# Reordering of the transposed-tile schedule in the chunked recurrence across the tensor, scalar and GpSimd queues

A Trainium2 kernel in raw Bass, reviewed for correctness before it was run.

## The reference

~~~python
import numpy as np
import jax
import jax.numpy as jnp
def _softmax(x, axis=-1):
    return jax.nn.softmax(x, axis=axis)
def _gelu(x):
    return jax.nn.gelu(x, approximate=True)
def _silu(x):
    return jax.nn.silu(x)
def _sigmoid(x):
    return jax.nn.sigmoid(x)
def _layernorm(x, axis=-1, eps=1e-05):
    m = jnp.mean(x, axis=axis, keepdims=True)
    v = jnp.var(x, axis=axis, keepdims=True)
    return (x - m) / jnp.sqrt(v + eps)
def _scatter_add(tgt, idx, src, axis=0):
    return tgt.at[idx].add(src)
def _segment_sum(src, seg, n):
    return jax.ops.segment_sum(src, seg, n)
kernel_name = 'mk_seq_postln_d1_jaxref_r4_2033ac'
def setup_inputs(seed: int=0):
    np.random.seed(seed)
    _w = jnp.asarray
    def _L0_attn_setup():
        import jax, jax.numpy as jnp
        import numpy as np
        from jax import lax
        B, S, HID = (4, 512, 512)
        NH, DK, DV, KW = (16, 128, 128, 4)
        def _dconv_causal(y, w, b):
            yt = jnp.transpose(y, (0, 2, 1))
            out = lax.conv_general_dilated(yt, w, window_strides=(1,), padding=[(w.shape[-1] - 1, 0)], dimension_numbers=('NCH', 'OIH', 'NCH'), feature_group_count=w.shape[0])
            return jnp.transpose(out + b[None, :, None], (0, 2, 1))
        def _delta_rule(q, k, v, a, beta):
            qs = jnp.moveaxis(q, 1, 0)
            ks = jnp.moveaxis(k, 1, 0)
            vs = jnp.moveaxis(v, 1, 0)
            as_ = jnp.moveaxis(a, 1, 0)
            bs = jnp.moveaxis(beta, 1, 0)
            def step(St, inp):
                q_t, k_t, v_t, a_t, b_t = inp
                err = jnp.einsum('bhvk,bhk->bhv', St, k_t) - v_t
                St = a_t[..., None] * St - (b_t[..., None] * err)[..., None] * k_t[:, :, None, :]
                o_t = jnp.einsum('bhvk,bhk->bhv', St, q_t)
                return (St, o_t)
            S0 = jnp.zeros(q.shape[:1] + (q.shape[2], v.shape[3], q.shape[3]), q.dtype)
            _, os_ = lax.scan(step, S0, (qs, ks, vs, as_, bs))
            return jnp.moveaxis(os_, 0, 1)
        key = jax.random.key(seed)
        ks = jax.random.split(key, 12)
        w = lambda k, shape, s=0.02: jax.random.normal(k, shape, jnp.float32) * s
        return {'x': jax.random.normal(ks[0], (B, S, HID), jnp.float32), 'Wq': w(ks[1], (HID, NH * DK)), 'Wk': w(ks[2], (HID, NH * DK)), 'Wv': w(ks[3], (HID, NH * DV)), 'Wa': w(ks[4], (HID, NH * DV)), 'ba': jnp.zeros((NH * DV,), jnp.float32), 'Wb': w(ks[5], (HID, NH)), 'bb': jnp.zeros((NH,), jnp.float32), 'Wg': w(ks[6], (HID, NH * DV)), 'Wo': w(ks[7], (NH * DV, HID)), 'cqw': w(ks[8], (NH * DK, 1, KW), 0.2), 'cqb': jnp.zeros((NH * DK,), jnp.float32), 'ckw': w(ks[9], (NH * DK, 1, KW), 0.2), 'ckb': jnp.zeros((NH * DK,), jnp.float32), 'cvw': w(ks[10], (NH * DV, 1, KW), 0.2), 'cvb': jnp.zeros((NH * DV,), jnp.float32), 'ln_w': jnp.ones((DV,), jnp.float32), 'ln_b': jnp.zeros((DV,), jnp.float32)}
    _L0_attn_in = _L0_attn_setup()
    def _L0_ffn_setup():
        import jax, jax.numpy as jnp
        import numpy as np
        D_MODEL = 512
        D_EXPERT = 2048
        EPS = 1e-08
        def ternary_quant(w):
            scale = jnp.mean(jnp.abs(w)) + EPS
            q = jnp.clip(jnp.round(w / scale), -1.0, 1.0) * scale
            return w + jax.lax.stop_gradient(q - w)
        key = jax.random.key(seed)
        k_x, k_up, k_gate, k_down = jax.random.split(key, 4)
        std_in = 1.0 / np.sqrt(D_MODEL)
        std_exp = 1.0 / np.sqrt(D_EXPERT)
        return {'x': jax.random.normal(k_x, (4, 512, D_MODEL), dtype=jnp.float32), 'W_up': jax.random.normal(k_up, (D_EXPERT, D_MODEL), dtype=jnp.float32) * std_in, 'W_gate': jax.random.normal(k_gate, (D_EXPERT, D_MODEL), dtype=jnp.float32) * std_in, 'W_down': jax.random.normal(k_down, (D_MODEL, D_EXPERT), dtype=jnp.float32) * std_exp}
    _L0_ffn_in = _L0_ffn_setup()
    _d = {'L0_attn_x': _L0_attn_in['x'], 'L0_attn_Wq': _L0_attn_in['Wq'], 'L0_attn_Wk': _L0_attn_in['Wk'], 'L0_attn_Wv': _L0_attn_in['Wv'], 'L0_attn_Wa': _L0_attn_in['Wa'], 'L0_attn_ba': _L0_attn_in['ba'], 'L0_attn_Wb': _L0_attn_in['Wb'], 'L0_attn_bb': _L0_attn_in['bb'], 'L0_attn_Wg': _L0_attn_in['Wg'], 'L0_attn_Wo': _L0_attn_in['Wo'], 'L0_attn_cqw': _L0_attn_in['cqw'], 'L0_attn_cqb': _L0_attn_in['cqb'], 'L0_attn_ckw': _L0_attn_in['ckw'], 'L0_attn_ckb': _L0_attn_in['ckb'], 'L0_attn_cvw': _L0_attn_in['cvw'], 'L0_attn_cvb': _L0_attn_in['cvb'], 'L0_attn_ln_w': _L0_attn_in['ln_w'], 'L0_attn_ln_b': _L0_attn_in['ln_b'], 'L0_ffn_W_up': _L0_ffn_in['W_up'], 'L0_ffn_W_gate': _L0_ffn_in['W_gate'], 'L0_ffn_W_down': _L0_ffn_in['W_down']}
    _x0 = _d['L0_attn_x']
    _d['L0_attn_x'] = jax.random.normal(jax.random.fold_in(jax.random.key(seed), 1), (4, 512, 512), dtype=_x0.dtype)
    del _x0
    return _d
def reference(L0_attn_x, L0_attn_Wq, L0_attn_Wk, L0_attn_Wv, L0_attn_Wa, L0_attn_ba, L0_attn_Wb, L0_attn_bb, L0_attn_Wg, L0_attn_Wo, L0_attn_cqw, L0_attn_cqb, L0_attn_ckw, L0_attn_ckb, L0_attn_cvw, L0_attn_cvb, L0_attn_ln_w, L0_attn_ln_b, L0_ffn_W_up, L0_ffn_W_gate, L0_ffn_W_down):
    def _L0_attn_ref(x, Wq, Wk, Wv, Wa, ba, Wb, bb, Wg, Wo, cqw, cqb, ckw, ckb, cvw, cvb, ln_w, ln_b):
        import jax, jax.numpy as jnp
        import numpy as np
        from jax import lax
        B, S, HID = (4, 512, 512)
        NH, DK, DV, KW = (16, 128, 128, 4)
        def _dconv_causal(y, w, b):
            yt = jnp.transpose(y, (0, 2, 1))
            out = lax.conv_general_dilated(yt, w, window_strides=(1,), padding=[(w.shape[-1] - 1, 0)], dimension_numbers=('NCH', 'OIH', 'NCH'), feature_group_count=w.shape[0])
            return jnp.transpose(out + b[None, :, None], (0, 2, 1))
        def _delta_rule(q, k, v, a, beta):
            qs = jnp.moveaxis(q, 1, 0)
            ks = jnp.moveaxis(k, 1, 0)
            vs = jnp.moveaxis(v, 1, 0)
            as_ = jnp.moveaxis(a, 1, 0)
            bs = jnp.moveaxis(beta, 1, 0)
            def step(St, inp):
                q_t, k_t, v_t, a_t, b_t = inp
                err = jnp.einsum('bhvk,bhk->bhv', St, k_t) - v_t
                St = a_t[..., None] * St - (b_t[..., None] * err)[..., None] * k_t[:, :, None, :]
                o_t = jnp.einsum('bhvk,bhk->bhv', St, q_t)
                return (St, o_t)
            S0 = jnp.zeros(q.shape[:1] + (q.shape[2], v.shape[3], q.shape[3]), q.dtype)
            _, os_ = lax.scan(step, S0, (qs, ks, vs, as_, bs))
            return jnp.moveaxis(os_, 0, 1)
        b, s, _ = x.shape
        silu = lambda z: z * jax.nn.sigmoid(z)
        q = silu(_dconv_causal(x @ Wq, cqw, cqb))
        k = silu(_dconv_causal(x @ Wk, ckw, ckb))
        v = silu(_dconv_causal(x @ Wv, cvw, cvb))
        q = q.reshape(b, s, NH, DK)
        k = k.reshape(b, s, NH, DK) * DK ** (-0.5)
        v = v.reshape(b, s, NH, DV)
        a = jax.nn.sigmoid(x @ Wa + ba).reshape(b, s, NH, DV)
        beta = jax.nn.sigmoid(x @ Wb + bb)
        o = _delta_rule(q, k, v, a, beta)
        mu = jnp.mean(o, axis=-1, keepdims=True)
        var = jnp.mean(jnp.square(o - mu), axis=-1, keepdims=True)
        o = (o - mu) * lax.rsqrt(var + 1e-05) * ln_w + ln_b
        g = jax.nn.sigmoid(x @ Wg).reshape(b, s, NH, DV)
        o = (o * g).reshape(b, s, NH * DV)
        return o @ Wo
    def _L0_ffn_ref(x, W_up, W_gate, W_down):
        import jax, jax.numpy as jnp
        import numpy as np
        D_MODEL = 512
        D_EXPERT = 2048
        EPS = 1e-08
        def ternary_quant(w):
            scale = jnp.mean(jnp.abs(w)) + EPS
            q = jnp.clip(jnp.round(w / scale), -1.0, 1.0) * scale
            return w + jax.lax.stop_gradient(q - w)
        wu = ternary_quant(W_up)
        wg = ternary_quant(W_gate)
        wd = ternary_quant(W_down)
        up = jnp.einsum('bsd,ed->bse', x, wu)
        gate = jnp.einsum('bsd,ed->bse', x, wg)
        hidden = jax.nn.silu(up) * gate
        return jnp.einsum('bse,de->bsd', hidden, wd)
    x = L0_attn_x
    x = _layernorm(x + _L0_attn_ref(x, L0_attn_Wq, L0_attn_Wk, L0_attn_Wv, L0_attn_Wa, L0_attn_ba, L0_attn_Wb, L0_attn_bb, L0_attn_Wg, L0_attn_Wo, L0_attn_cqw, L0_attn_cqb, L0_attn_ckw, L0_attn_ckb, L0_attn_cvw, L0_attn_cvb, L0_attn_ln_w, L0_attn_ln_b), axis=-1)
    x = _layernorm(x + _L0_ffn_ref(x, L0_ffn_W_up, L0_ffn_W_gate, L0_ffn_W_down), axis=-1)
    return x
_drawn_inputs = setup_inputs
def setup_inputs(seed=0):
    import zlib
    import numpy as np
    out = dict(_drawn_inputs(seed))
    spreads = {'L0_attn_ba': (0.0, 0.8),
     'L0_attn_bb': (0.0, 0.8),
     'L0_attn_cqb': (0.0, 0.1),
     'L0_attn_ckb': (0.0, 0.1),
     'L0_attn_cvb': (0.0, 0.1),
     'L0_attn_ln_w': (1.0, 0.6),
     'L0_attn_ln_b': (0.0, 0.1)}
    factors = {'L0_attn_Wa': 4.037, 'L0_attn_Wb': 2.784}
    for name, (base, spread) in spreads.items():
        noise = np.random.default_rng([zlib.crc32(name.encode()), seed]).standard_normal(out[name].shape)
        drawn = base * np.exp(spread * noise) if base else spread * noise
        out[name] = jnp.asarray(drawn.astype(out[name].dtype))
    for name, factor in factors.items():
        out[name] = (out[name] * factor).astype(out[name].dtype)
    return out
~~~

## The kernel before

This version passed the check below.

Parts that the change does not touch are left out, as marked.

~~~python
import numpy as np
import concourse.bass as bass
from concourse import mybir
from contextlib import ExitStack
F32 = mybir.dt.float32
F32R = mybir.dt.float32r
ALU = mybir.AluOpType
ACT = mybir.ActivationFunctionType
AX = mybir.AxisListType
P = 128
B, S, HID = 4, 512, 512
NH, DV, KW = 16, 128, 4
E = 2048
HB = NH * B
CH = 32
NCH = S // CH
BL = 8
NBL = CH // BL
PAIRS = BL * (BL - 1) // 2
KT = HID // P
TOK = B * S
CT = B * CH
Z_MIN = -17.25
EPS = 1e-5
# ... lines 25 to 27 left out
class Mem:
    def __init__(self, nc, ctx, phase):
        self.nc, self.ctx, self.phase = nc, ctx, phase
    def sb(self, name, shape, dt=F32):
        return self.ctx.enter_context(self.nc.sbuf_tensor(f"{self.phase}_{name}", shape, dt))
    def ps(self, name):
        return self.ctx.enter_context(self.nc.psum_tensor(f"{self.phase}_{name}", [P, 512], F32))
    def sem(self, name):
        return self.ctx.enter_context(self.nc.semaphore(f"{self.phase}_{name}"))
# ... lines 37 to 41 left out
def projections(nc, x, w_mats, ba, wb, bb, conv_w, conv_b, scr):
    with ExitStack() as ctx:
# ... lines 44 to 92 left out
        NT = TOK // P
        w_dram = [w.rearrange("(k p) (h c) -> p h k c", p=P, c=P) for w in w_mats]
        st_dram = {n: scr[n].rearrange("n c h t -> c h n t") for n in outs}
        A, V, Q, K, G = range(5)
        YB = {V: 0, Q: 1, K: 0}
        CV = {V: 0, Q: 1, K: 2}
        PER_MAT = B
        TILES = 5 * PER_MAT
        bank = [ps[j % 5] for j in range(TILES)]
        N_PR = 21
        block = ctx.enter_context(nc.Block())
        @block.sync
        def _(sp):
# ... lines 106 to 160 left out
            for n in s_st:
                sp.wait_ge(s_st[n], (32 if n == "r" else 16) * NH)
        @block.gpsimd
        def _(pool):
# ... lines 165 to 168 left out
            nc.gpsimd.memset(r_out[:, :, :, :, :], 0.0).then_inc(s_g, 4)
            at = lambda t, i: t[:, :, :].rearrange("p b (c n i) -> p i b c n", n=NBL, i=BL)[:, i]
            to = lambda t, i: t[:, :, :, :].rearrange("p c b (n i) -> p i b c n", i=BL)[:, i]
            tA, tI = outs["A"], outs["vt"]
            rv = r_out[:, :, :, :, :].rearrange("p i c b n -> p i b c n")
            mid = BL // 2
            nc.gpsimd.memset(to(tA, mid - 1), 1.0)
            def head(h, first):
                n = [0]
                def step(ins):
                    n[0] += 1
                    ins.then_inc(s_pr, 1)
                    return n[0]
                def mul(out, in0, in1, after=None):
                    if after:
                        pool.wait_ge(s_pr, N_PR * h + after)
# ... lines 185 to 210 left out
                for j in range(1, NBL):
                    before = rv[:, 1, :, :, j - 1:j] if j > 1 else rv[:, 0, :, :, 0:1]
                    k = mul(rv[:, 1, :, :, j:j + 1], before, rv[:, 0, :, :, j:j + 1], k)
                step(nc.gpsimd.tensor_copy(rv[:, 1, :, :, 0:1], rv[:, 0, :, :, 0:1]))
# ... lines 215 to 219 left out
        def _(act):
# ... lines 221 to 236 left out
            def head(h, first, more):
# ... lines 238 to 242 left out
                def rows(mat):
# ... lines 244 to 250 left out
                    split(mat)
                def silu(mat, n=None):
                    act.wait_ge(s_tap, 12 * h + KW * (CV[mat] + 1))
                    src = cv[CV[mat]]
                    if n:
# ... lines 256 to 258 left out
                        nc.scalar.activation(out, src[:, :, :].rearrange("p b (c t) -> p b c t", t=CH), ACT.Silu).then_inc(s_silu, 1)
                    else:
                        nc.scalar.activation(src[:, :, :], src[:, :, :], ACT.Silu).then_inc(s_silu, 1)
                act.wait_ge(s_z, 4 * h + 4)
# ... lines 263 to 286 left out
        def _(pe):
# ... lines 288 to 307 left out
            def head(h, first):
                for mat in range(5):
                    pe.wait_ge(s_wlo, 5 * h + mat + 2)
                    for b in range(B):
# ... lines 312 to 318 left out
                        elif before < PER_MAT:
                            pe.wait_ge(s_z, 4 * h + before + 1)
                        else:
                            pe.wait_ge(s_y, 12 * h + before - PER_MAT + 1)
                        product(bank[j][:, :], mat, b).then_inc(s_mm, 1)
# ... lines 324 to 327 left out
        def _(dve):
# ... lines 329 to 342 left out
            dve.wait_ge(s_bst, 16 * B)
            tile = lambda t, b: t[:, b, :].rearrange("p (c t) -> p c t", t=CH)
            def scaled_v(h):
                dve.wait_ge(s_silu, 3 * h + 1)
# ... lines 347 to 352 left out
            def head(h, first, more):
# ... lines 354 to 357 left out
                def taps_of(mat):
# ... lines 359 to 365 left out
                    yy, out = y[YB[mat]], cv[n][:, :, :]
                    tap = lambda k: taps[:, bass.ds(h, 1), n, k:k + 1].rearrange("p a k -> p (a k)")
                    bias = cbias[:, bass.ds(h, 1), n:n + 1].rearrange("p a k -> p (a k)")
                    nc.vector.tensor_scalar(out, yy[:, :, KW - 1:], tap(KW - 1), bias, ALU.mult, ALU.add).then_inc(s_tap, 1)
# ... lines 370 to 378 left out
                dve.wait_ge(s_exp, h + 1)
                nc.vector.tensor_scalar(ra[:, :, :], ra[:, :, :], 1.0, None, ALU.add).then_inc(s_ra, 1)
                dve.wait_ge(s_ra, h + 1)
                dve.wait_ge(s_bb, 16 * h + 16)
# ... lines 383 to 400 left out
def weight_piece(views, i, j):
    return views[i][:, 4 * j:4 * j + 4, :] if i < 2 else views[i][:, j, :, :]
def recurrence(nc, scr, mats, part):
    GR = HB // 4
    off = [sum(BL - 1 - i for i in range(j)) for j in range(BL)]
    HALF, QUART = HB // 2, HB // 4
    with ExitStack() as ctx:
# ... lines 408 to 412 left out
        W = m.sb("W", [P, HB, CH])
        O = [m.sb(f"O{i}", [P, HB, CH]) for i in range(2)]
        X = m.sb("X", [P, HB, CH])
        XT = m.sb("XT", [P, GR, P])
# ... lines 417 to 420 left out
        UT = m.sb("UT", [P, HB, P])
# ... lines 422 to 438 left out
        s_cr = m.sem("cr")
        s_xc = [m.sem(f"xc{i}") for i in range(2)]
        s_gw = [m.sem(f"gw{i}") for i in range(2)]
        s_gc = m.sem("gc")
        s_gb = [m.sem(f"gb{i}") for i in range(NBL)]
        s_tp = m.sem("tp")
        s_te = m.sem("te")
        s_dp = m.sem("dp")
        s_de = m.sem("de")
        s_gm = [m.sem(f"gm{i}") for i in range(2)]
        s_w = m.sem("w")
        s_x = [m.sem(f"x{i}") for i in range(2)]
        s_m = m.sem("m")
        s_wv = m.sem("wv")
        s_wn = [m.sem(f"wn{i}") for i in range(2)]
        s_sv = m.sem("sv")
        s_ngx = m.sem("ngx")
        s_rs = [m.sem(f"rs{i}") for i in range(2)]
        s_us = m.sem("us")
        s_os = [m.sem(f"os{i}") for i in range(2)]
        s_fw = [m.sem(f"fw{i}") for i in range(4)]
        s_fa = m.sem("fa")
        T_START, T_CH = 12, 32
        T_X = [[0, 9, 12, 20], [15, 25, 29, 5]]
        T_LATER = [[2, 3], [14, 17]]
        T_FIRST = [[24, 27], [28, 31]]
        T_GRAM = [4, 7, 8, 11]
        T_KT = [18, 19, 22, 23]
        T_PAST = [{4: 3}, {}, {}, {3: 2, 6: 3, 10: 2, 17: 3, 21: 4, 26: 3, 30: 7}]
        D_START, D_CH = 6, 32
        D_CROSS = [[0, 9, 15, 30], [16, 25, 31, 14]]
        D_STATE = [17, 21, 1, 5]
        D_S = [26, 27, 28, 29, 10, 11, 12, 13]
        D_PAST = [{0: 9, 13: 2}, {}, {}, {16: 9, 25: 5, 31: 15}]
        FIRST, MIDDLE, LATE, LAST = range(4)
        SUMS = [0, 0, 0, 0, 0, 0, 0, 4, 8, 11, 16, 21, 25, 29, 34, 39, 44]
        FILL = [0, 0, 0, 0, 0, 0, 0, 0]
        all_decays = Gm[:, :, :, :, :].rearrange("p g a i t -> p (g a i t)").rearrange("p (c x) -> p c x", c=NCH)
        decay_rows = crow[0:HB, 0:NCH, :]
        block = ctx.enter_context(nc.Block())
        flat = lambda t: t.rearrange("p h t -> p (h t)")
        PIECES = 12
        ff_views = weight_views(mats)
        ff_stage = [flat(kq[0][:, 0, :, :]), flat(kq[0][:, 1, :, :]), flat(crow[:, 0:16, :]), flat(crow[:, 16:32, :])]
        window = lambda w: (slice(16 * w, 16 * w + 16), slice(max(16 * w - BL, 0), 16 * w + BL))
        solved = lambda c, n: 2 * (NBL * c + n + 2)
        turn = lambda c, n, hf: 2 * NBL * c + [[0, 2, 3, 5], [4, 6, 7, 9]][hf][n] - 1
        scaled = lambda c, n, hf: 27 * turn(c, n, hf) + 1
        @block.sync
        def _(sp):
            def load(dst, name, c, sem):
                sp.dma_start(flat(dst), flat(scr[name][c, :, :, :])).then_inc(sem, 16)
# ... lines 491 to 523 left out
            def cycle(c, p, kind):
                at, at_d = T_START + T_CH * c, D_START + D_CH * c
                if kind != FIRST:
                    sp.wait_ge(s_x[1], solved(c - 1, 3))
                    load_gb(c, 3)
                if kind != FIRST and kind != LAST:
                    sp.wait_ge(s_tp, at + T_X[1][3] + 1)
                    load_rr(c + 1, 1 - p)
                if kind == LAST:
                    feed_forward_weights(4, 8)
                    store_o(c - 1, 1 - p, at_d)
                    feed_forward_weights(8, PIECES)
                    return
                for j in range(4):
                    write_gram(c + 1, at + T_GRAM[j], j)
                compact(c + 1)
                sp.wait_ge(s_us, 8 * c + 4)
                load_crow(c, 1)
                if kind != FIRST:
                    store_o(c - 1, 1 - p, at_d)
                sp.wait_ge(s_wv, 2 * c + 2)
                sp.wait_ge(s_w, 2 * c + 2)
# ... lines 546 to 555 left out
                load_gb(c + 1, 1)
                sp.wait_ge(s_tp, at + T_KT[3] + 1)
                if kind == LATE:
                    feed_forward_weights(0, 2)
                else:
                    load_kq(c + 2, p)
                sp.wait_ge(s_us, 8 * (c + 1))
                if kind == LATE:
                    feed_forward_weights(2, 4)
                else:
                    load_crow(c + 1, 0)
                sp.wait_ge(s_x[1], solved(c, 2))
# ... lines 568 to 584 left out
            load_crow(0, 0)
            cycle(0, 0, FIRST)
            for i in range(NCH // 2 - 2):
                for p in range(2):
# ... lines 589 to 595 left out
        def over_cycles(eng, cycle):
            cycle(0, 0, 0, 0, FIRST)
            for i in range(NCH // 2 - 2):
                cycle(i * 2 + 1, i, i + 1, 1, MIDDLE)
# ... lines 600 to 604 left out
        def _(pool):
# ... lines 606 to 621 left out
            nc.gpsimd.affine_select(out=rows, in_=rows, compare_op=ALU.is_ge, fill=0.0, base=BL - 1,
                                    pattern=[[CH, 4], [BL, NBL], [0, BL]], channel_multiplier=-1).then_inc(s_mask, 1)
            def masked(made, w, hf):
                pool.wait_ge(s_te, made + 1 + 4)
                for a, steps in enumerate(window(w)):
# ... lines 627 to 637 left out
            def with_gates(c, n):
                pool.wait_ge(s_ngl, 16 * (c + 1))
                pool.wait_ge(s_gb[n], 16 * (c + 1))
                for t in range(BL - 1):
                    w = BL - 1 - t
                    pairs = gb[n][:, :, off[t]:off[t] + w]
                    last = tt(pairs, pairs, ng[:, :, BL * n + t + 1:BL * (n + 1)], ALU.mult)
                last.then_inc(s_m, 1)
            def cycle(c, lower, upper, p, kind):
                at, at_d = T_START + T_CH * c, D_START + D_CH * c
                more = kind != LAST
                def rescale(n, hf):
                    pool.wait_ge(s_tp, at + T_X[hf][n] + 2)
                    xx = X[:, HALF * hf:HALF * (hf + 1), 0:BL * (n + 1)]
                    by = rr[p][:, 0, HALF * hf:HALF * (hf + 1), n + 1:n + 2].broadcast_to([P, HALF, BL * (n + 1)])
                    tt(xx, xx, by, ALU.mult).then_inc(s_rs[hf], 1)
                less_v(c, at_d - D_CH + D_S[3], 0)
                pool.wait_ge(s_rl[p], 32 * lower + 32)
                rescale(0, 0)
                if more:
                    pool.wait_ge(s_crl, 32 * c + 16)
                    pool.wait_ge(s_dp, at_d - D_CH + D_S[3] + 1)
                    decay(0)
                masked(at + T_LATER[0][1], 1, 0)
                if more:
                    decay(1)
                with_gates(c, 2)
                rescale(1, 0)
                if more:
                    decay(2)
                    decay(3)
                with_gates(c, 3)
                rescale(2, 0)
                less_v(c, at_d + D_S[7], 1)
                rescale(0, 1)
                masked(at + T_LATER[1][1], 1, 1)
                if more:
                    pool.wait_ge(s_crl, 32 * c + 32)
                    pool.wait_ge(s_dp, at_d + D_S[7] + 1)
                    decay(4)
                    decay(5)
                    decay(6)
                rescale(1, 1)
                if more:
                    decay(7)
                    with_gates(c + 1, 0)
                    with_gates(c + 1, 1)
                rescale(2, 1)
                if more:
                    masked(at + T_FIRST[0][1], 0, 0)
                    masked(at + T_FIRST[1][1], 0, 1)
            pool.wait_ge(s_mask, 4)
            for hf in range(2):
                masked(8 + 2 * hf + 1, 0, hf)
            with_gates(0, 0)
            with_gates(0, 1)
            over_cycles(pool, cycle)
        @block.scalar
        def _(act):
            def copy_t(at, j, out, by=1):
                act.wait_ge(s_tp, at + j + 1)
                nc.scalar.activation(out, psT[j % 2][:, :].rearrange("p (g k) -> p g k", g=4), ACT.Copy).then_inc(s_te, by)
            def absolute(k):
                j = k // 4
                if k % 4 == 0:
                    act.wait_ge(s_fw[j % 4], 16 * (j // 4 + 1))
                piece = ff_stage[j % 4][:, 512 * (k % 4):512 * (k % 4) + 512]
                nc.scalar.activation(piece, piece, ACT.Abs, accum_out=part[:, k // 16, k % 16:k % 16 + 1]).then_inc(s_fa, 1)
            def copy_gram(at, t, j, c, fresh=False, by=1):
                if j >= 2 or not fresh:
                    act.wait_ge(s_gw[j % 2], 16 * (2 * c + j // 2))
                act.wait_ge(s_tp, at + t + 1)
                nc.scalar.activation(gst[:, j % 2, :], psT[t % 2][0:CH, :], ACT.Copy).then_inc(s_te, by)
            def copy_key(at, t, w, hf, j, by=1):
                act.wait_ge(s_tp, at + t + 1)
                src = psT[t % 2][:, :].rearrange("p (g a i t) -> p g a i t", g=4, a=2, i=4)
                g = 8 * hf + 4 * j
                for a, steps in enumerate(window(w)):
                    part = slice(16 - (steps.stop - steps.start), 16)
                    last = nc.scalar.activation(Gm[:, g:g + 4, a, :, steps], src[:, :, 1 - a, :, part], ACT.Copy)
                last.then_inc(s_te, by)
            def copy_x(at, past, c, n, hf):
                act.wait_ge(s_x[hf], solved(c, n))
                nc.scalar.activation(X[:, HALF * hf:HALF * (hf + 1), BL * n:BL * (n + 1)], x_of[hf], ACT.Copy).then_inc(s_xc[hf], 1)
                for j in range(2):
                    t = T_X[hf][n] + j
                    copy_t(at, t, XT[:, 8 * hf + 4 * j:8 * hf + 4 * j + 4, :], past.get(t, 1))
            def cycle(c, lower, upper, p, kind):
                at = T_START + T_CH * c
                past = T_PAST[kind]
                more = kind != LAST
                def copy_kt(j):
                    copy_t(at, T_KT[j], KTr[:, 4 * j:4 * j + 4, :])
                def key(which, w, hf, j):
                    t = which[hf][j]
                    copy_key(at, t, w, hf, j, past.get(t, 1))
                def next_gram(j):
                    if more:
                        copy_gram(at, T_GRAM[j], j, c + 1, by=past.get(T_GRAM[j], 1))
                def absolutes(part):
                    if kind >= LATE:
                        sums = SUMS[part + (8 if kind == LAST else 0):][:2]
                        for k in range(sums[0], sums[1]):
                            absolute(k)
                copy_x(at, past, c, 0, 0)
                key(T_LATER, 1, 0, 0)
                key(T_LATER, 1, 0, 1)
                next_gram(0)
                absolutes(0)
                if kind != FIRST:
                    copy_x(at, past, c - 1, 3, 1)
                next_gram(1)
                next_gram(2)
                absolutes(1)
                copy_x(at, past, c, 1, 0)
                next_gram(3)
                absolutes(2)
                act.wait_ge(s_ngl, 16 * (c + 1))
                if kind != FIRST:
                    act.wait_ge(s_sv, scaled(c - 1, 3, 1))
                nc.scalar.activation(ngx[:, :, :], ng[:, HALF:HB, CH // 2:CH], ACT.Copy).then_inc(s_ngx, 1)
                copy_x(at, past, c, 2, 0)
                key(T_LATER, 1, 1, 0)
                absolutes(3)
                copy_x(at, past, c, 0, 1)
                key(T_LATER, 1, 1, 1)
                if more:
                    copy_kt(0)
                    copy_kt(1)
                absolutes(4)
                copy_x(at, past, c, 3, 0)
                if more:
                    copy_kt(2)
                    copy_kt(3)
                    key(T_FIRST, 0, 0, 0)
                absolutes(5)
                copy_x(at, past, c, 1, 1)
                absolutes(6)
                if more:
                    key(T_FIRST, 0, 0, 1)
                    key(T_FIRST, 0, 1, 0)
                copy_x(at, past, c, 2, 1)
                absolutes(7)
                if more:
                    key(T_FIRST, 0, 1, 1)
            for j in range(4):
                copy_gram(0, j, j, 0, True)
            for j in range(4):
                act.wait_ge(s_tp, 4 + j + 1)
                nc.scalar.activation(decay_rows[:, 4 * j:4 * j + 4, :], psT[j % 2][0:HB, :].rearrange("p (c v) -> p c v", c=4), ACT.Copy).then_inc(s_te, 1)
            for hf in range(2):
                for j in range(2):
                    copy_key(0, 8 + 2 * hf + j, 0, hf, j)
            over_cycles(act, cycle)
            copy_x(T_START + T_CH * NCH, {}, NCH - 1, 3, 1)
            for k in range(SUMS[-1], 4 * PIECES):
                absolute(k)
        @block.tensor
        def _(pe):
            pe.wait_ge(s_id, 3)
            def bank_t(at, j):
                pe.wait_ge(s_te, at + j + 3)
                return psT[j % 2]
            def bank_d(at, j):
                pe.wait_ge(s_de, at + j + 1)
                return psD[j % 4]
            def busy(bank, count):
                for _ in range(count):
# ... lines 806 to 824 left out
            def state_products(at, d, p, j, by=1, fill=0):
# ... lines 826 to 830 left out
                last.then_inc(s_dp, by)
            def x_transposes(at, past, c, n, hf):
                t = T_X[hf][n]
                fill = FILL[2 * n + hf] if past is not T_PAST[LAST] else 4
                if fill:
                    busy(bank_t(at, t), fill)
# ... lines 837 to 839 left out
                for j in range(2):
                    g = 8 * hf + 4 * j
                    transposes(at, t + j, [flat(X[:, 4 * g + 4 * q:4 * g + 4 * q + 4, :]) for q in range(4)], past.get(t + j, 1))
            def cross(at, at_d, past, c, n, hf):
                kinds = 2 if n + 1 < NBL else 1
                d = D_CROSS[hf][n]
                pe.wait_ge(s_te, at + T_X[hf][n] + 2 + 4)
                pe.wait_ge(s_gm[hf], 4 * c + 2 * min(n, 1) + 2)
                bank = bank_d(at_d, d)
                for q in range(8):
                    g = 8 * hf + q
                    last = nc.tensor.matmul(bank[:, 64 * q:64 * q + 32 * kinds].rearrange("p (a i t) -> p a i t", i=4, t=BL),
                                            XT[:, g, :], Gm[:, g, 0:kinds, :, BL * n:BL * (n + 1)], start=True, stop=True)
                last.then_inc(s_dp, past.get(d, 1))
            def state(at, at_d, r):
                pe.wait_ge(s_te, at + T_X[r // 2][3] + r % 2 + 1 + 4)
                for together in ((0, 1), (2, 3)):
                    pe.wait_ge(s_de, at_d + D_STATE[r] + together[-1] + 1)
                    banks = {i: psD[(D_STATE[r] + i) % 4] for i in together}
                    for q in range(4):
                        for i in together:
                            rows = slice(CH * i, CH * (i + 1))
                            last = nc.tensor.matmul(banks[i][:, q * P:(q + 1) * P], KTr[rows, 4 * r + q, :], XT[rows, 4 * r + q, :],
                                                    start=True, stop=True)
                            if q == 3:
                                last.then_inc(s_dp, 1)
            def cycle(c, lower, upper, p, kind):
                at, at_d = T_START + T_CH * c, D_START + D_CH * c
                past, past_d = T_PAST[kind], D_PAST[kind]
                more = kind != LAST
                def key(which, pk, w, hf, j):
                    t = which[hf][j]
                    key_product(at, t, pk, w, hf, j, past.get(t, 1))
                def next_gram(j):
                    if more:
                        gram(at, T_GRAM[j], 1 - p, j, past.get(T_GRAM[j], 1))
                def key_transposes(j):
                    if more:
                        transposes(at, T_KT[j], [flat(kq[p][:, 0, 4 * g:4 * g + 4, :]) for g in range(4 * j, 4 * j + 4)])
                def products(first, pk):
                    for r in range(2):
                        pe.wait_ge(s_de, at_d + D_STATE[first // 2 + r] + 4 + 4)
                        if first == 0:
                            key(T_FIRST, pk, 0, r, 1 - r)
                        for j in (first + 2 * r, first + 2 * r + 1):
                            state_products(at_d, D_S[j], pk, j, past_d.get(D_S[j], 1), fill=0)
                x_transposes(at, past, c, 0, 0)
                key(T_LATER, p, 1, 0, 0)
                cross(at, at_d, past_d, c, 0, 0)
                key(T_LATER, p, 1, 0, 1)
                if more:
                    pe.wait_ge(s_kq[1 - p], 32 * upper + 32)
                next_gram(0)
                if kind != FIRST:
                    x_transposes(at, past, c - 1, 3, 1)
                next_gram(1)
                if kind != FIRST:
                    state(at, at_d, 2)
                next_gram(2)
                x_transposes(at, past, c, 1, 0)
                if kind != FIRST:
                    state(at, at_d, 3)
                cross(at, at_d, past_d, c, 1, 0)
                next_gram(3)
                if kind != FIRST:
                    products(4, p)
                else:
                    for j in range(4, 8):
                        state_products(at_d, D_S[j], p, j, past_d.get(D_S[j], 1))
                x_transposes(at, past, c, 2, 0)
                if kind != FIRST:
                    cross(at, at_d, past_d, c - 1, 3, 1)
                cross(at, at_d, past_d, c, 2, 0)
                key(T_LATER, p, 1, 1, 0)
                x_transposes(at, past, c, 0, 1)
                key(T_LATER, p, 1, 1, 1)
                cross(at, at_d, past_d, c, 0, 1)
                key_transposes(0)
                key_transposes(1)
                x_transposes(at, past, c, 3, 0)
                key_transposes(2)
                key_transposes(3)
                if more:
                    state(at, at_d, 0)
                    key(T_FIRST, 1 - p, 0, 0, 0)
                x_transposes(at, past, c, 1, 1)
                if more:
                    state(at, at_d, 1)
                cross(at, at_d, past_d, c, 1, 1)
                if more:
                    products(0, 1 - p)
                x_transposes(at, past, c, 2, 1)
                cross(at, at_d, past_d, c, 3, 0)
                cross(at, at_d, past_d, c, 2, 1)
                if more:
                    key(T_FIRST, 1 - p, 0, 1, 1)
            pe.wait_ge(s_kq[0], 32)
            for j in range(4):
                gram(0, j, 0, j)
            pe.wait_ge(s_te, 4)
            for j in range(4):
                state_products(D_START - D_CH, D_S[j], 0, j, by=3 if j == 3 else 1)
            pe.wait_ge(s_cr, 16)
            for j in range(NCH // 4):
                bank = bank_t(0, 4 + j)
                for q in range(4):
                    decays = all_decays[:, 4 * j + q, :].rearrange("p (h n) -> p h n", n=NBL)[:, :, NBL - 1]
                    last = nc.tensor.transpose(bank[0:HB, q * P:(q + 1) * P], decays, ident[:, :])
                last.then_inc(s_tp, 1)
            for hf in range(2):
                for j in range(2):
                    key_product(0, 8 + 2 * hf + j, 0, 0, hf, j)
            over_cycles(pe, cycle)
            at, at_d = T_START + T_CH * NCH, D_START + D_CH * NCH
            x_transposes(at, {}, NCH - 1, 3, 1)
            cross(at, at_d, {}, NCH - 1, 3, 1)
        @block.vector
        def _(dve):
            tt = nc.vector.tensor_tensor
            blocks = lambda t: t.rearrange("p h (n t) -> p h n t", t=BL)
            groups = lambda t: t.rearrange("p (g i) t -> p g i t", i=4)
            def tile(at, j):
                dve.wait_ge(s_dp, at + j + 1)
# ... lines 963 to 975 left out
            def solve(c, n, hf, early=0):
                k = turn(c, n, hf) + early
                if n == 0:
                    dve.wait_ge(s_w, 2 * c + hf + 1)
                    dve.wait_ge(s_ngl, 16 * (c + 1))
                else:
                    dve.wait_ge(s_wn[hf], 6 * c + 2 * n)
                gates = ng[:, HALF * hf:HALF * (hf + 1), BL * n:BL * (n + 1)]
# ... lines 984 to 991 left out
                for t in range(BL - 1):
# ... lines 993 to 998 left out
                    for q, qs, hs in quarters:
                        dve.wait_ge(s_sv, 27 * k + 1 + 4 * t + q + 1)
                        done = s_sv if w > 1 else s_x[hf]
                        tt(xs[:, qs, t + 1:BL], xs[:, qs, t + 1:BL], tmp[:, hs, 0:w], ALU.add).then_inc(done, 1)
            def cross(at, past, c, n, hf, p):
                d = D_CROSS[hf][n]
                src = tile(at, d)[:, :].rearrange("p (g a i t) -> p g a i t", g=8, a=2, i=4)
# ... lines 1006 to 1011 left out
                if n + 1 < NBL:
                    dve.wait_ge(s_wn[hf], 6 * c + 2 * n + 1)
                    dve.wait_ge(s_wv, 2 * c + hf + 1)
                    tt(w_of[hf], w_of[hf], W[:, hs, BL * (n + 1):BL * (n + 2)], ALU.add).then_inc(s_wn[hf], 1)
            def state(at, c, r):
                dve.wait_ge(s_us, 8 * c + 2 * (r + 1))
                for i in range(4):
                    uu = UT[:, 16 * r:16 * r + 16, :].rearrange("p (q i) v -> p q i v", i=4)[:, :, i, :]
                    tt(uu, uu, tile(at, D_STATE[r] + i)[:, :].rearrange("p (q v) -> p q v", q=4), ALU.add).then_inc(s_de, 1)
            def cycle(c, lower, upper, p, kind):
                at = D_START + D_CH * c
                past = D_PAST[kind]
                solve(c, 0, 0, early=1 if kind == FIRST else 0)
                if kind != FIRST:
                    cross(at - D_CH, {}, c - 1, 3, 0, 1 - p)
                    cross(at - D_CH, {}, c - 1, 2, 1, 1 - p)
                    solve(c - 1, 3, 1)
                cross(at, past, c, 0, 0, p)
                solve(c, 1, 0)
                if kind != FIRST:
                    state(at, c - 1, 2)
                    state(at, c - 1, 3)
                cross(at, past, c, 1, 0, p)
                solve(c, 2, 0)
                for j in range(4, 8):
                    start(at, p, j, past.get(D_S[j], 1))
                first_v(at, c, 1)
                solve(c, 0, 1)
                if kind != FIRST:
                    cross(at, {}, c - 1, 3, 1, 1 - p)
                cross(at, past, c, 2, 0, p)
                solve(c, 3, 0)
                cross(at, past, c, 0, 1, p)
                solve(c, 1, 1)
                if kind != LAST:
                    state(at, c, 0)
                    state(at, c, 1)
                cross(at, past, c, 1, 1, p)
                solve(c, 2, 1)
                if kind != LAST:
# ... lines 1052 to 1057 left out
            for j in range(4):
                start(D_START - D_CH, 0, j, 3 if j == 3 else 1)
            first_v(D_START - D_CH, 0, 0)
            over_cycles(dve, cycle)
            at = D_START + D_CH * NCH
            cross(at - D_CH, D_PAST[LAST], NCH - 1, 3, 0, 1)
            cross(at - D_CH, D_PAST[LAST], NCH - 1, 2, 1, 1)
            solve(NCH - 1, 3, 1, early=-1)
            cross(at, {}, NCH - 1, 3, 1, 1)
def attention_out(nc, x, wo, ln_w, ln_b, scr, res, stat):
    with ExitStack() as ctx:
# ... lines 1069 to 1125 left out
        wo_in = [t[:, :, :].rearrange("p (h y) t -> p h (y t)", h=4) for t in (og[0], g_first)] + [t[:, :, :] for t in wo_more]
        heads = lambda t: t[:, :, :].rearrange("p j (y t) -> p (j y) t", t=CT)
        a_in = [a_first[:, :, :], heads(wo_more[0])]
        g_in = [g_first[:, :, :], heads(wo_more[1])]
        block = ctx.enter_context(nc.Block())
        four = lambda t, j: t[:, 4 * j:4 * j + 4, :].rearrange("p h t -> p (h t)")
        @block.sync
        def _(sp):
            flat = lambda t: t.rearrange("p h t -> p (h t)")
            def load(dst, name, c, sem):
                sp.dma_start(flat(dst[:, :, :]), flat(scr[name][c, :, :, :])).then_inc(sem, 16)
# ... lines 1137 to 1259 left out
        def _(pe):
            pe.wait_ge(s_id, 2)
            def to_tokens(c, p, first=False):
                pe.wait_ge(s_oa, c + 1)
                for j in range(4):
                    if not first:
                        pe.wait_ge(s_na if j < 2 else s_nv, 2 * (c - 1) + j % 2 + 1)
                    for q in range(4):
                        last = nc.tensor.transpose(ps[j][:, q * P:(q + 1) * P], o_in[p][:, 4 * j + q, :], ident[:, :])
                    last.then_inc(s_t, 1)
            def to_channels(c, first=False):
                for j in range(4):
                    pe.wait_ge(s_na if j < 2 else s_nv, 2 * c + j % 2 + 1)
                    if j >= 2 or not first:
                        pe.wait_ge(s_ev, 4 * c + j - 1)
# ... lines 1275 to 1298 left out
        def _(dve):
            dve.wait_ge(s_c, 33)
            def means(c):
# ... lines 1302 to 1304 left out
                dve.wait_ge(s_sum, 4 * c + 4)
                nc.vector.tensor_scalar(nmu[:, :], sums[:, :], -1.0 / DV, None, ALU.mult).then_inc(s_mu, 1)
                nc.vector.tensor_scalar(mu[:, :], sums[:, :], 1.0 / DV, None, ALU.mult).then_inc(s_mu, 1)
            def normal(c, first=False):
                dve.wait_ge(s_dev, c + 1)
# ... lines 1310 to 1369 left out
def ternary(nc, mats, tern, scales, part):
    NP = E * HID // P // HID
    COUNT = float(E * HID)
    MAGIC = 1.5 * 2.0 ** 23
# ... lines 1374 to 1444 left out
def feed_forward(nc, tern, scales, res, stat, out):
    EB = E // 512
    with ExitStack() as ctx:
# ... lines 1448 to 1486 left out
        block = ctx.enter_context(nc.Block())
        tile = lambda t, c: t[:, bass.ds(c, 1), :].rearrange("p o d -> p (o d)")
        out_v = out.rearrange("b (c t) d -> c b t d", t=CH)
        @block.sync
# ... lines 1491 to 1601 left out
        def _(dve):
# ... lines 1603 to 1621 left out
            def output(c, i, p):
# ... lines 1623 to 1628 left out
                nc.vector.bn_stats(bn[:, :], ys[p][:, :]).then_inc(s_bn, 1)
            def statistics(c, between):
                dve.wait_ge(s_bn, c + 1)
                between()
                nc.vector.bn_aggr(mv[:, :], bn[:, :]).then_inc(s_mv, 1)
            def chunk(c, i, p, more, first=False):
# ... lines 1635 to 1641 left out
                if first:
                    x1_next()
                else:
                    statistics(c - 1, x1_next)
                h_lo(c, 0)
# ... lines 1647 to 1667 left out
            output(NCH - 1, NCH // 2 - 1, 1)
            statistics(NCH - 1, lambda: None)
            last_norm(NCH - 1, 1)
def layer(nc, x, Wq, Wk, Wv, Wa, ba, Wb, bb, Wg, Wo, cqw, cqb, ckw, ckb, cvw, cvb, ln_w, ln_b, W_up, W_gate, W_down, out):
    scr = {n: nc.dram_tensor(f"scratch_{n}", (NCH, P, NH, CT), F32, kind="Internal").ap() for n in ("q", "k", "ng", "vt", "A", "g", "o")}
    scr["beta"] = nc.dram_tensor("scratch_beta", (NH, TOK), F32, kind="Internal").ap()
    scr["r"] = nc.dram_tensor("scratch_r", (2, NCH, P, NH, B, NBL), F32, kind="Internal").ap()
    scr["crow"] = nc.dram_tensor("scratch_crow", (NCH, HB, P), F32, kind="Internal").ap()
    scr["gram"] = nc.dram_tensor("scratch_gram", (NCH, (BL - 1) * HB * CH + NBL * (BL * HB * CH + BL)), F32, kind="Internal").ap()
    scr["pairs"] = nc.dram_tensor("scratch_pairs", (NCH, NBL, HB, PAIRS), F32, kind="Internal").ap()
# ... lines 1678 to 1689 left out
_INS = ["x", "Wq", "Wk", "Wv", "Wa", "ba", "Wb", "bb", "Wg", "Wo", "cqw", "cqb", "ckw", "ckb", "cvw", "cvb", "ln_w", "ln_b",
        "W_up", "W_gate", "W_down"]
def kernel(**inputs):
# ... lines 1693 to 1698 left out
    for name in _INS:
        full = f"L0_ffn_{name}" if name.startswith("W_") else f"L0_attn_{name}"
        a = _np.ascontiguousarray(inputs[full])
        arrays[f"in_{name}"] = a
        args.append(nc.dram_tensor(f"in_{name}", a.shape, _mybir.dt.from_np(a.dtype), kind="ExternalInput").ap())
    args.append(nc.dram_tensor("out_0", (B, S, HID), _mybir.dt.float32, kind="ExternalOutput").ap())
# ... lines 1705 to 1708 left out
~~~

## The change

The change renumbers the 32 tiles that pass through the two `psT` banks in each cycle, so that the X transposes on the critical path are made earlier and grams, key products and key transposes fill the gaps. The scalar queue gains a `between` hook in `copy_x`, so that an unrelated eviction runs while the tensor queue transposes the newly copied X. The last T_FIRST key tile is evicted and masked at the start of the next cycle. `T_PAST` is rewritten to keep the counts right in the first and last cycles.

~~~diff
--- before.py
+++ after.py
@@ -458,14 +458,14 @@
         s_os = [m.sem(f"os{i}") for i in range(2)]
         s_fw = [m.sem(f"fw{i}") for i in range(4)]
         s_fa = m.sem("fa")
         T_START, T_CH = 12, 32
-        T_X = [[0, 9, 12, 20], [15, 25, 29, 5]]
-        T_LATER = [[2, 3], [14, 17]]
-        T_FIRST = [[24, 27], [28, 31]]
-        T_GRAM = [4, 7, 8, 11]
-        T_KT = [18, 19, 22, 23]
-        T_PAST = [{4: 3}, {}, {}, {3: 2, 6: 3, 10: 2, 17: 3, 21: 4, 26: 3, 30: 7}]
+        T_X = [[0, 8, 12, 18], [14, 24, 27, 4]]
+        T_LATER = [[2, 3], [16, 17]]
+        T_FIRST = [[26, 29], [30, 31]]
+        T_GRAM = [6, 7, 10, 11]
+        T_KT = [20, 21, 22, 23]
+        T_PAST = [{3: 3}, {}, {}, {5: 3, 9: 3, 19: 5, 25: 2, 28: 8}]
         D_START, D_CH = 6, 32
         D_CROSS = [[0, 9, 15, 30], [16, 25, 31, 14]]
         D_STATE = [17, 21, 1, 5]
         D_S = [26, 27, 28, 29, 10, 11, 12, 13]
@@ -657,8 +657,10 @@
                 if more:
                     pool.wait_ge(s_crl, 32 * c + 16)
                     pool.wait_ge(s_dp, at_d - D_CH + D_S[3] + 1)
                     decay(0)
+                if kind != FIRST:
+                    masked(at - T_CH + T_FIRST[1][1], 0, 1)
                 masked(at + T_LATER[0][1], 1, 0)
                 if more:
                     decay(1)
                 with_gates(c, 2)
@@ -684,9 +686,8 @@
                     with_gates(c + 1, 1)
                 rescale(2, 1)
                 if more:
                     masked(at + T_FIRST[0][1], 0, 0)
-                    masked(at + T_FIRST[1][1], 0, 1)
             pool.wait_ge(s_mask, 4)
             for hf in range(2):
                 masked(8 + 2 * hf + 1, 0, hf)
             with_gates(0, 0)
@@ -715,11 +716,13 @@
                 for a, steps in enumerate(window(w)):
                     part = slice(16 - (steps.stop - steps.start), 16)
                     last = nc.scalar.activation(Gm[:, g:g + 4, a, :, steps], src[:, :, 1 - a, :, part], ACT.Copy)
                 last.then_inc(s_te, by)
-            def copy_x(at, past, c, n, hf):
+            def copy_x(at, past, c, n, hf, between=None):
                 act.wait_ge(s_x[hf], solved(c, n))
                 nc.scalar.activation(X[:, HALF * hf:HALF * (hf + 1), BL * n:BL * (n + 1)], x_of[hf], ACT.Copy).then_inc(s_xc[hf], 1)
+                if between:
+                    between()
                 for j in range(2):
                     t = T_X[hf][n] + j
                     copy_t(at, t, XT[:, 8 * hf + 4 * j:8 * hf + 4 * j + 4, :], past.get(t, 1))
             def cycle(c, lower, upper, p, kind):
@@ -738,49 +741,47 @@
                     if kind >= LATE:
                         sums = SUMS[part + (8 if kind == LAST else 0):][:2]
                         for k in range(sums[0], sums[1]):
                             absolute(k)
-                copy_x(at, past, c, 0, 0)
+                def last_key():
+                    copy_key(at - T_CH, T_FIRST[1][1], 0, 1, 1)
+                copy_x(at, past, c, 0, 0, last_key if kind != FIRST else None)
                 key(T_LATER, 1, 0, 0)
-                key(T_LATER, 1, 0, 1)
-                next_gram(0)
                 absolutes(0)
                 if kind != FIRST:
-                    copy_x(at, past, c - 1, 3, 1)
-                next_gram(1)
+                    copy_x(at, past, c - 1, 3, 1, lambda: key(T_LATER, 1, 0, 1))
+                else:
+                    key(T_LATER, 1, 0, 1)
+                next_gram(0)
+                absolutes(1)
+                copy_x(at, past, c, 1, 0, lambda: next_gram(1))
                 next_gram(2)
-                absolutes(1)
-                copy_x(at, past, c, 1, 0)
                 next_gram(3)
                 absolutes(2)
                 act.wait_ge(s_ngl, 16 * (c + 1))
                 if kind != FIRST:
                     act.wait_ge(s_sv, scaled(c - 1, 3, 1))
                 nc.scalar.activation(ngx[:, :, :], ng[:, HALF:HB, CH // 2:CH], ACT.Copy).then_inc(s_ngx, 1)
                 copy_x(at, past, c, 2, 0)
-                key(T_LATER, 1, 1, 0)
                 absolutes(3)
                 copy_x(at, past, c, 0, 1)
-                key(T_LATER, 1, 1, 1)
+                key(T_LATER, 1, 1, 0)
+                absolutes(4)
+                copy_x(at, past, c, 3, 0, lambda: key(T_LATER, 1, 1, 1))
                 if more:
                     copy_kt(0)
                     copy_kt(1)
-                absolutes(4)
-                copy_x(at, past, c, 3, 0)
+                    copy_kt(2)
+                absolutes(5)
+                copy_x(at, past, c, 1, 1, (lambda: copy_kt(3)) if more else None)
                 if more:
-                    copy_kt(2)
-                    copy_kt(3)
                     key(T_FIRST, 0, 0, 0)
-                absolutes(5)
-                copy_x(at, past, c, 1, 1)
                 absolutes(6)
+                copy_x(at, past, c, 2, 1)
+                absolutes(7)
                 if more:
                     key(T_FIRST, 0, 0, 1)
                     key(T_FIRST, 0, 1, 0)
-                copy_x(at, past, c, 2, 1)
-                absolutes(7)
-                if more:
-                    key(T_FIRST, 0, 1, 1)
             for j in range(4):
                 copy_gram(0, j, j, 0, True)
             for j in range(4):
                 act.wait_ge(s_tp, 4 + j + 1)
@@ -878,51 +879,52 @@
                         transposes(at, T_KT[j], [flat(kq[p][:, 0, 4 * g:4 * g + 4, :]) for g in range(4 * j, 4 * j + 4)])
                 def products(first, pk):
                     for r in range(2):
                         pe.wait_ge(s_de, at_d + D_STATE[first // 2 + r] + 4 + 4)
-                        if first == 0:
-                            key(T_FIRST, pk, 0, r, 1 - r)
+                        if (first, r) == (0, 0):
+                            key(T_FIRST, pk, 0, 0, 0)
+                        if (first, r) == (4, 1):
+                            next_gram(3)
                         for j in (first + 2 * r, first + 2 * r + 1):
                             state_products(at_d, D_S[j], pk, j, past_d.get(D_S[j], 1), fill=0)
                 x_transposes(at, past, c, 0, 0)
                 key(T_LATER, p, 1, 0, 0)
                 cross(at, at_d, past_d, c, 0, 0)
                 key(T_LATER, p, 1, 0, 1)
                 if more:
                     pe.wait_ge(s_kq[1 - p], 32 * upper + 32)
+                if kind != FIRST:
+                    x_transposes(at, past, c - 1, 3, 1)
                 next_gram(0)
                 if kind != FIRST:
-                    x_transposes(at, past, c - 1, 3, 1)
+                    state(at, at_d, 2)
                 next_gram(1)
-                if kind != FIRST:
-                    state(at, at_d, 2)
-                next_gram(2)
                 x_transposes(at, past, c, 1, 0)
                 if kind != FIRST:
                     state(at, at_d, 3)
                 cross(at, at_d, past_d, c, 1, 0)
-                next_gram(3)
+                next_gram(2)
                 if kind != FIRST:
                     products(4, p)
                 else:
                     for j in range(4, 8):
                         state_products(at_d, D_S[j], p, j, past_d.get(D_S[j], 1))
+                    next_gram(3)
                 x_transposes(at, past, c, 2, 0)
                 if kind != FIRST:
                     cross(at, at_d, past_d, c - 1, 3, 1)
                 cross(at, at_d, past_d, c, 2, 0)
+                x_transposes(at, past, c, 0, 1)
                 key(T_LATER, p, 1, 1, 0)
-                x_transposes(at, past, c, 0, 1)
+                cross(at, at_d, past_d, c, 0, 1)
                 key(T_LATER, p, 1, 1, 1)
-                cross(at, at_d, past_d, c, 0, 1)
+                x_transposes(at, past, c, 3, 0)
                 key_transposes(0)
                 key_transposes(1)
-                x_transposes(at, past, c, 3, 0)
+                if more:
+                    state(at, at_d, 0)
                 key_transposes(2)
                 key_transposes(3)
-                if more:
-                    state(at, at_d, 0)
-                    key(T_FIRST, 1 - p, 0, 0, 0)
                 x_transposes(at, past, c, 1, 1)
                 if more:
                     state(at, at_d, 1)
                 cross(at, at_d, past_d, c, 1, 1)
@@ -931,8 +933,10 @@
                 x_transposes(at, past, c, 2, 1)
                 cross(at, at_d, past_d, c, 3, 0)
                 cross(at, at_d, past_d, c, 2, 1)
                 if more:
+                    key(T_FIRST, 1 - p, 0, 0, 1)
+                    key(T_FIRST, 1 - p, 0, 1, 0)
                     key(T_FIRST, 1 - p, 0, 1, 1)
             pe.wait_ge(s_kq[0], 32)
             for j in range(4):
                 gram(0, j, 0, j)
~~~

## The check

The check is the build for the chip, then a run in the instruction-level simulator with its race detector on. The run must end, and the outputs must be finite and agree with the reference within bounds. The ways it can end:

A. it passes
B. a data race: two accesses to the same memory (SBUF, PSUM or DRAM) that nothing orders, a PSUM bank conflict among them
C. a semaphore race: a wait that different increments can meet, or an increment or clear that is not ordered with a wait and can change what the wait sees
D. deadlock or hang: instructions wait on each other for ever, whether the build finds the cycle, the simulator stops, or the run times out
E. NaN or inf turns up in an output or on the way
F. wrong values: finite, but they differ from the reference by more than the check allows
G. a read of memory that was never written or still holds another tile's data, or an access out of bounds
H. the build refuses the kernel: no space, an operand or instruction that the hardware rules do not allow, or a check of the builder such as low-precision accumulation
I. the chip stops the program with an error

## The review, before the run

**Tile order.** The new tables cover 0 to 31 exactly once. The tensor queue makes X00 0,1; LATER 2,3; the old chunk's X31 4,5; grams 6,7; X10 8,9; grams 10,11; X20 12,13; X01 14,15; LATER 16,17; X30 18,19; KT 20–23; X11 24,25; FIRST 26; X21 27,28; FIRST 29,30,31. The scalar queue evicts in the same order, with tile 31 evicted by `last_key` in the next cycle. That eviction comes before tile 1, whose bank needs it, so no cycle of waits forms.

**Counts.** FIRST lacks 4,5, and `{3: 3}` covers them. LAST lacks 6,7,10,11,20–23,26,29–31 and the following 0–3. The entries 5:3, 9:3, 19:5, 25:2 and 28:8 cover all of these. Bank reuse across the jumps holds: tile 27 waits for `at+30`, and tile 25 raises `s_te` from `at+29` to `at+31`. The order of `psD` tiles is unchanged.

**Gm and masks.** `s_gm[1]` still receives w=0 before w=1 for each chunk, and FIRST skips the moved `masked` because the prologue did it. Tiles 30 and 31 overwrite hf 1, w=0 after `cross(c,0,1)` and `cross(c,1,1)`. Tiles 16 and 17 follow `cross(c-1,3,1)`. Safe.

**X and XT.** Each `copy_x` writes X after the scalar queue has evicted the previous transposes of that half. Each XT write follows a tile that the tensor queue made after the last `cross` or `state` that read that half. Safe.

**Grams and loads.** Gram 2 waits for gram 0's store through `s_gw`. The sync queue needs only tile 4 before it reaches that store, so this is safe. `load_kq(c + 2, p)` after tile 23 follows the last use of `kq[p]`.

**Longer waits.** Tile 3's eviction now sits behind `s_x[1]` for chunk c-1, and tile 17's behind `s_x[0]` for block 3. Neither solve needs the mask it delays, so no deadlock shows.

**KTr, the least trusted place.** `copy_kt(j)` on the scalar queue writes `KTr[:, 4 * j:4 * j + 4, :]` from tile `T_KT[j]`. `state` on the tensor queue reads `KTr[rows, 4 * r + q, :]`, so `state(r)` needs the eviction of KT r. Its only wait on the scalar queue is `pe.wait_ge(s_te, at + T_X[r // 2][3] + r % 2 + 1 + 4)`, which names the X tile.

- Before: `T_X[0][3]` was 20 and KT 0, KT 1 were 18, 19. Waiting for tile 20 or 21 therefore also covered the key copies.
- After: `T_X[0][3]` is 18 and KT 0, KT 1 are 20, 21. `state(at, at_d, 0)` waits for `at+23`, which is tile 18. Its KTr groups 0–3 come from tile 20, which needs `at+25`.
- The tensor queue's strongest earlier `s_te` wait is the bank wait of tile 21, `at+24`, which means tile 19 is evicted. Tile 22 would wait for tile 20 (`at+25`), but `key_transposes(2)` now comes after `state(at, at_d, 0)`.
- The `s_de` waits inside `state` are `at_d+19` and `at_d+21`, evictions of D tiles 14 and 16 by the vector queue. Those depend on crosses and solves, not on the copy of tile 20.

Nothing orders the scalar write of KTr groups 0–3 before the matmul that reads them, in any cycle with `more`, cycle 0 included. Tile 21's transposes and the copy of tile 20 can both start when tile 19 is evicted, so the accesses are also close in time.

`state(1)` is saved by tile 25's bank wait, which needs tile 23 evicted. `state(2)` and `state(3)` run in the next cycle after tiles 4 and 5, so they are safe too.

The first exposure is cycle 0. If the read actually ran ahead of the write there, it would take unwritten KTr, and later chunks would see the previous chunk's keys. The race detector should report the unordered pair first.

Chances: A 8%, B 80%, C 1%, D 3%, E 3%, F 2%, G 2%, H 1%, I 0%.

Forecast: B.

## The result

The version failed with a data race.

~~~text
RaceCondition: Single-core race (core 0)
READ(pb_KT) without proper synchronization with prior op WRITE(pb_KT) which is Activation instruction #482, but this READ is only synchronized with Activation instructions through #481.
Prior Instruction I-3852 : ACT Activation wait:S[pb_tp]>=33 out=[dt.float32@pb_KT_set:[[2048, 128], [1, 512]]] in=[dt.float32@pb_ps0_set:[[512, 128], [1, 512]], 0, 1, 0] func=ActivationFunctionType.Copy  update:S[pb_te]++1
Current Instruction I-5731 :  PE Matmult wait:S[pb_de]>=25 out=[dt.float32@pb_ps3_set:[[512, 128], [1, 128]]] in=[dt.float32@pb_XT_set:[[2048, 32], [1, 128]], dt.float32@pb_KT_set:[[2048, 32], [1, 128]]] start_tensor_calc=True stop_tensor_calc=True tile_size=(32, 128) tile_position=(0, 0) 
~~~

## The repair

A later version passed the same check. Against the failing version:

~~~diff
--- before.py
+++ after.py
@@ -848,18 +848,20 @@
                 pe.wait_ge(s_gm[hf], 4 * c + 2 * min(n, 1) + 2)
                 bank = bank_d(at_d, d)
                 for q in range(8):
                     g = 8 * hf + q
                     last = nc.tensor.matmul(bank[:, 64 * q:64 * q + 32 * kinds].rearrange("p (a i t) -> p a i t", i=4, t=BL),
                                             XT[:, g, :], Gm[:, g, 0:kinds, :, BL * n:BL * (n + 1)], start=True, stop=True)
                 last.then_inc(s_dp, past.get(d, 1))
             def state(at, at_d, r):
                 pe.wait_ge(s_te, at + T_X[r // 2][3] + r % 2 + 1 + 4)
+                if r < 2:
+                    pe.wait_ge(s_te, at + T_KT[r] + 1 + 4)
                 for together in ((0, 1), (2, 3)):
                     pe.wait_ge(s_de, at_d + D_STATE[r] + together[-1] + 1)
                     banks = {i: psD[(D_STATE[r] + i) % 4] for i in together}
                     for q in range(4):
                         for i in together:
                             rows = slice(CH * i, CH * (i + 1))
                             last = nc.tensor.matmul(banks[i][:, q * P:(q + 1) * P], KTr[rows, 4 * r + q, :], XT[rows, 4 * r + q, :],
                                                     start=True, stop=True)
                             if q == 3:
~~~

## Why

**The access pair.** The prior instruction is the scalar copy with `wait:S[pb_tp]>=33`, writing 512 columns of `pb_KT`. `copy_t` waits for `at + j + 1`. In cycle 0, `at` is `T_START` = 12, and `T_KT[0]` = 20 gives 12 + 20 + 1 = 33. So this is `copy_kt(0)`, which writes `KTr` groups 0–3.

The current instruction is a matmul with `wait:S[pb_de]>=25`, reading 32 rows of `pb_XT` and `pb_KT`. In cycle 0, `at_d` is 6. For `r` = 0 the first pair in `state` waits for 6 + `D_STATE[0]` + 1 + 1 = 6 + 17 + 2 = 25. So this is `state(at, at_d, 0)`, which reads the same `KTr` groups.

**The missing order.** The only scalar-side wait in `state` was `pe.wait_ge(s_te, at + T_X[r // 2][3] + r % 2 + 1 + 4)`. It names an X tile and guarantees `KTr` only if the key copies come before that X tile in the scalar queue.
- Before the change they did. `T_X[0][3]` was 20 and `T_KT` began 18, 19, so waiting for tile 20 covered both copies.
- After it, `T_X[0][3]` is 18 and `T_KT` begins 20, 21. The wait asks for 12 + 23 = 35, tile 18. The bank wait for tile 21's transposes raises that to 36, tile 19. Tile 20's eviction is 37.

The shortfall is one tile. The tool says the read is synchronized "only" through scalar instruction #481, while the write is #482. In cycle 0 no sum-of-absolutes work sits between the two, so #481 fits tile 19's eviction.

The tensor queue's reorder removed the other cover. `key_transposes(2)` and `key_transposes(3)` used to precede `state(at, at_d, 0)`. Tile 22's bank wait would need tile 20 evicted, but these calls now follow the state product.

**The repair.** `if r < 2:` with `pe.wait_ge(s_te, at + T_KT[r] + 1 + 4)` names the real producer. For `r` = 0 it asks for 12 + 25 = 37 in cycle 0, exactly the key copy's increment. This is a true order between writer and reader, so it cures the fault. It adds no cycle of waits: tile 20's transposes precede `state(at, at_d, 0)` on the tensor queue, and the repaired version passed.

For `r` = 1 the wait appears redundant. Tile 25's bank wait already asks for `at + 28`, tile 23, though the body of `transposes`, where that wait should stand, is left out. For `r` = 2 and 3 none is needed. They run in the next cycle and wait for its tiles 4 and 5, after all key copies of the previous cycle. A wait for `r` = 0 alone should be enough (not run).

The repair leaves the new tile tables, `T_PAST`, the `between` hooks and the moved mask as they were. The pass therefore shows that none of them needed changing for this check.

**Not settled.** The report shows the pair unordered. It calls the write the prior operation, but it does not show the simulated times of the two, nor what the output would have been. The effect of the added wait on run time is not shown.

## On a chip

Yes, it can do harm there. The Trainium skill's "Trainium Architecture — The Big Picture" says the engines run in parallel, order only through semaphores, and that unsynchronised access to the same memory is a real hazard; by the code, an early read would then take unwritten keys in cycle 0 or the previous chunk's keys later. How often the matmul would win on silicon is not shown.

## The review in hindsight

The review was right. The deciding step was to treat `KTr` as a second operand of `state` with its own producer, and to compare its tile numbers with the wait before and after: "After: `T_X[0][3]` is 18 and KT 0, KT 1 are 20, 21."

It then looked for an accidental cover and closed it with numbers: the strongest earlier wait is `at+24`, and "`key_transposes(2)` now comes after `state(at, at_d, 0)`". The tool's #481 against #482 matches that one-tile gap, and its `S[pb_de]>=25` is the `at_d+19` the review computed, with `at_d` = 6. The review also separated `state(0)` from `state(1)` to `state(3)`, which the repair does not contradict.

Two steps rest on lines left out: the `at+24` of tile 21 and "`state(1)` is saved by tile 25's bank wait" both take it that `transposes` calls `bank_t`. The tool's #481 supports this for tile 21, since the wait in `state` alone would reach only tile 18's eviction, #480. The repair adds a wait for `r` = 1 too, so no run tests the `state(1)` claim alone.

## What to carry to other kernels

When a schedule is renumbered, list every operand of every consumer and check that its wait covers each operand's producer. A wait that names one tile covers another only while something orders that other tile's eviction before the named one's; here that was their order in one queue. Look as well for cover that came from a neighbouring call, such as a bank-reuse wait, when that call moves behind the consumer. Once the order that covered a producer changes, look for what orders it now; where nothing does, the consumer has to be ordered behind that producer again, for example by a wait that names it.
